# A change to a kernel

A Trainium2 kernel in Tile for eight cores. Each change is traced through the code before it is run; then its result is given, and at the end why.

## The inputs

From the reference program:

~~~python
kernel_name = 'mk_vit_tower_d1_tok_img768_r4_ff21cc'
~~~

The reference program's inputs, by name, type and shape, before any split over the cores:

~~~text
x: bfloat16 [32, 3, 96, 96]
L0_tok_ln_weight: bfloat16 [3840]
L0_tok_ln_bias: bfloat16 [3840]
L0_tok_proj_weight: bfloat16 [192, 3840]
L0_tok_proj_bias: bfloat16 [192]
L0_attn_time_decay: bfloat16 [192]
L0_attn_time_first: bfloat16 [192]
L0_attn_mix_k: bfloat16 [192]
L0_attn_mix_v: bfloat16 [192]
L0_attn_mix_r: bfloat16 [192]
L0_attn_Wk: bfloat16 [192, 192]
L0_attn_Wv: bfloat16 [192, 192]
L0_attn_Wr: bfloat16 [192, 192]
L0_attn_Wo: bfloat16 [192, 192]
L0_ffn_gate_weight: bfloat16 [16, 192]
L0_ffn_Wg: bfloat16 [16, 768, 192]
L0_ffn_Wu: bfloat16 [16, 768, 192]
L0_ffn_Wd: bfloat16 [16, 192, 768]
L0_ffn_Ws_g: bfloat16 [384, 192]
L0_ffn_Ws_u: bfloat16 [384, 192]
L0_ffn_Ws_d: bfloat16 [192, 384]
~~~

## The kernel

This version passes the check below.

~~~python
import numpy as np
import ml_dtypes
import concourse.bass as bass
from concourse import mybir
A = mybir.AluOpType
AF = mybir.ActivationFunctionType
BF = mybir.dt.bfloat16
F32 = mybir.dt.float32
G8 = [list(range(8))]
ROUNDS = 3
SPANS = ((0, 4), (4, 7), (7, 9))
NEG = -1.0e38
AMAX = 41.0
def input_shard_spec():
    c = ("core_a", "core_b", "hbm")
    return {
        "x": (c, None, None, None),
        "L0_tok_proj_weight": (c, None),
        "L0_tok_proj_bias": (c,),
        "L0_ffn_gate_weight": (c, None),
        "L0_ffn_Wg": (c, None, None),
        "L0_ffn_Wu": (c, None, None),
        "L0_ffn_Wd": (c, None, None),
    }
def _early():
    m = np.zeros((6, 18), np.float32)
    m[1:5, 1:17] += 1
    m[1:5, 0:16] += 1
    m[1:5, 2:18] += 1
    m[0:4, 1:17] += 1
    m[2:6, 1:17] += 1
    a = np.zeros((128, 335), np.float32)
    P = np.arange(128)
    a[:, :128] = np.eye(128)
    a[:, 128] = P % 6 != 0
    a[:, 129] = P % 6 != 5
    a[:108, 130] = m.reshape(108)
    a[:, 131:239] = m.reshape(1, 108)
    a[:96, 239:335] = (P[:96, None] % 24) == (np.arange(96)[None, :] % 24)
    return a.astype(ml_dtypes.bfloat16)
def _consts():
    bf = np.zeros((128, 2048), np.float32)
    o = {}
    pos = 0
    def put(name, arr):
        nonlocal pos
        bf[: arr.shape[0], pos : pos + arr.shape[1]] = arr
        o[name] = (pos, arr.shape[1])
        pos += arr.shape[1]
    P = np.arange(128)
    half, R, q = P // 64, (P // 8) % 8, P % 8
    key = R * 16 + half * 8 + q
    put("tri", (key[:, None] < key[None, :]).astype(np.float32))
    put("utri", (key[:, None] >= key[None, :]).astype(np.float32))
    put("s0", np.repeat((P[:, None] < 64).astype(np.float32), 128, 1))
    put("s1", np.repeat((P[:, None] >= 64).astype(np.float32), 128, 1))
    put("blk", ((P[:, None] // 64) == (P[None, :] // 64)).astype(np.float32))
    q16 = half * 8 + q
    for i in range(4):
        put(f"bs{i}", (q16[:, None] + 16 * i == np.arange(64)[None, :]).astype(np.float32))
    for c, (i0, i1) in enumerate(SPANS):
        for hf in range(2):
            o_ = np.arange(16 * (i1 - i0))
            src = (o_ % 8) * 9 + i0 + o_ // 16
            put(f"bb{c}{hf}", (P[:72, None] == src[None, :]) * ((o_ % 16) // 8 == hf)[None, :])
    put("iota", np.tile(np.arange(1, 145, dtype=np.float32)[None], (128, 1)))
    f = np.zeros((128, 32), np.float32)
    f[:, 0] = (P % 64) + 1
    f[0, 1] = 1
    f[64, 2] = 1
    f[:, 3] = P < 64
    f[:, 4] = P >= 64
    f[:96, 8:32] = (P[:96, None] % 24) == np.arange(24)[None, :]
    return bf[:, :pos].astype(ml_dtypes.bfloat16), o, f
def kernel(tc, ins, outs):
    nc = tc.nc
    V, S, PL, PE, SY = nc.vector, nc.scalar, nc.gpsimd, nc.tensor, nc.sync
    cb, co, cf = _consts()
    cb_d = nc.inline_tensor(cb, name="cbf")
    id_d = nc.inline_tensor(_early(), name="idn")
    cf_d = nc.inline_tensor(cf, name="cf32")
    with tc.sbuf_pool(name="sb", bufs=1) as sb, tc.tile_pool(name="ps", bufs=1, space=bass.MemoryType.PSUM) as pp:
        def T(shape, dt, name):
            return sb.tile(shape, dt, name=name)
        nb = [0]
        def bank(shape, dt):
            nb[0] += 1
            return pp.tile(shape, dt, name=f"bank{nb[0]}", tag="bank", bufs=4)
        def dbl(shape, dt):
            nb[0] += 1
            return pp.tile(shape, dt, name=f"dbl{nb[0]}", tag="dbl", bufs=2)
        ms = tc.manual_schedule()
        with ms:
            x = ins["x"]
            W = ins["L0_tok_proj_weight"]
            lnw, lnb = ins["L0_tok_ln_weight"], ins["L0_tok_ln_bias"]
            X = T([72, 18, 96], BF, "X")
            wt = T([96, 960], BF, "wt")
            lt = T([96, 960], BF, "lt")
            lb = T([96, 960], BF, "lb")
            idt = T([128, 335], BF, "idt")
            cbt = T(list(cb.shape), BF, "cbt")
            cft = T([128, 32], F32, "cft")
            pbt = T([128, 24], BF, "pbt")
            eff = T([96, 3, 6, 18], BF, "eff")
            effB = T([96, 3, 6, 18], BF, "effB")
            xw = T([72, 6, 18, 18], BF, "xw")
            eps = T([128, 1], F32, "eps")
            amx = T([128, 1], F32, "amx")
            dz = T([128, 512], BF, "dz")
            V.memset(dz[:], 0.0)
            SY.dma_start(out=wt[:], in_=W[:, :].rearrange("d (g k) -> g d k", g=4))
            S.dma_start(out=lt[:], in_=lnw[:].rearrange("(g k) -> g k", g=4).unsqueeze(1).to_broadcast([4, 24, 960]))
            vec = T([96, 5, 2], BF, "vec")
            for k, (i, nme) in enumerate(((2, "mix_k"), (3, "mix_v"), (4, "mix_r"), (0, "time_decay"), (1, "time_first"))):
                PL.dma_start(out=vec[:, i, :], in_=ins["L0_attn_" + nme][:].rearrange("(a p) -> p a", p=96))
                if k == 0:
                    PL.dma_start(out=X[:, 1:17, :].rearrange("p r w -> p (r w)"), in_=x.rearrange("b c (h p) w -> (b c h) (p w)", p=16))
            V.memset(X[:, 0:18:17, :], 0.0)
            V.memset(eff[:], 0.0)
            V.memset(effB[:], 0.0)
            V.memset(xw[:, 0, :, 0:1], 0.0)
            V.memset(xw[:, 5, :, 17:18], 0.0)
            V.memset(eps[:], 1e-5)
            V.memset(amx[:], AMAX)
            xa = x.rearrange("b c (h p) w -> (b c h) p w", p=16)
            SY.dma_start(out=X[0:71, 17, :], in_=xa[1:72, 0, :])
            S.dma_start(out=X[1:72, 0, :], in_=xa[0:71, 15, :])
            SY.dma_start(out=idt[:], in_=id_d[:])
            S.preload_act_table_set("natural_log_exp_and_others")
            SY.dma_start(out=lb[:], in_=lnb[:].rearrange("(g k) -> g k", g=4).unsqueeze(1).to_broadcast([4, 24, 960]))
            SY.dma_start(out=cft[:], in_=cf_d[:])
            SY.dma_start(out=pbt[:], in_=ins["L0_tok_proj_bias"][:].unsqueeze(0).to_broadcast([128, 24]))
            wn = {}
            for nme in ["Wk", "Wr", "Wv", "Wo"]:
                wn[nme] = T([96, 2, 192], BF, "n" + nme)
                SY.dma_start(out=wn[nme][:], in_=ins["L0_attn_" + nme].rearrange("(a p) c -> p a c", p=96))
            gall = T([128, 2, 192], BF, "gall")
            SY.dma_start(out=cbt[:], in_=cb_d[:])
            SY.dma_start(out=gall[:], in_=ins["L0_ffn_gate_weight"][:, :].unsqueeze(0).to_broadcast([128, 2, 192]))
            def C(name, p=128, a=0, b=None):
                if name == "ident":
                    return idt[:p, a : (128 if b is None else b)]
                s, n = co[name]
                return cbt[:p, s + a : s + (n if b is None else b)]
            dbank = bank([128, 512], F32)
            def warm(n, w=512):
                for _ in range(n):
                    PE.matmul(dbank[:, 0:w], dz[:, 0:128], dz[:, 0:w], start=True, stop=True)
            WT = T([108, 8, 288], BF, "WT")
            W2 = T([72, 8, 24], BF, "W2")
            XTt = T([96, 2, 2, 8, 72], BF, "XT")
            XT = [XTt[:, :, h_] for h_ in range(2)]
            X2 = T([128, 9, 192], BF, "X2")
            NC = 3
            NI = [i1 - i0 for i0, i1 in SPANS]
            Z = [T([128, NI[c], 192], BF, f"Z{c}") for c in range(NC)]
            O = [T([128, NI[c], 192], BF, f"O{c}") for c in range(NC)]
            tw = T([96, 960], BF, "tw")
            xwf = xw[:].rearrange("p w r j -> p w (r j)")
            xT = T([108, 4, 3, 144], BF, "xT")
            xs = T([108, 4, 3, 144], BF, "xs")
            pay = T([108, 288], BF, "pay")
            bpart = T([96, 2], F32, "bpart")
            mb = T([96, 108], BF, "mb")
            junk = T([128, 960], BF, "junk")
            junk2 = T([128, 960], BF, "junk2")
            bpb = T([96, 72], F32, "bpb")
            pay2 = T([72, 24], BF, "pay2")
            st = T([72, 8], F32, "st")
            xh = X[:, 0:18:17, :]
            def window(cp, w):
                a0, a1 = (1 if w == 0 else 0), (17 if w == 5 else 18)
                cp(out=xw[:, w, :, a0:a1], in_=X[:, :, 16 * w - 1 + a0 : 16 * w - 1 + a1])
            warm(12)
            V.tensor_tensor(out=tw[:], in0=wt[:], in1=lt[:], op=A.mult)
            t5 = tw[:].rearrange("p (r j s c) -> p s c r j", r=4, j=16, s=5)
            V.tensor_copy(out=eff[:, :, 1:5, 1:17], in_=t5[:, 0])
            S.copy(out=effB[:, :, 0:4, 1:17], in_=t5[:, 3])
            S.activation(out=junk[:96, :960], in_=tw[:], func=AF.Copy, scale=-1.0 / 3840, accum_out=bpart[:, 0:1])
            w_ = effB[:, :, 2:6, 1:17]
            PL.tensor_tensor(out=w_, in0=w_, in1=t5[:, 4], op=A.add)
            for b, s in ((0, 1), (2, 2)):
                w_ = eff[:, :, 1:5, b : b + 16]
                V.tensor_tensor(out=w_, in0=w_, in1=t5[:, s], op=A.add)
            S.activation(out=mb[:], in_=idt[:96, 131:239], func=AF.Copy, scale=bpart[:, 0:1])
            V.tensor_tensor(out=xh, in0=xh, in1=idt[:72, 128:130].unsqueeze(2).to_broadcast([72, 2, 96]), op=A.mult)
            for w in (0, 1):
                window(S.copy, w)
            for w in (2, 3, 4, 5):
                window(V.tensor_copy, w)
            vf = T([96, 5, 2], F32, "vf")
            om = T([96, 3, 2], F32, "om")
            um = T([96, 2], F32, "um")
            V.tensor_copy(out=vf[:], in_=vec[:])
            V.tensor_scalar(out=om[:], in0=vf[:, 2:5], scalar1=-1.0, scalar2=1.0, op0=A.mult, op1=A.add)
            V.tensor_scalar(out=um[:], in0=vf[:, 1], scalar1=-1.0, scalar2=AMAX, op0=A.mult, op1=A.add)
            psW = bank([108, 3, 96], F32)
            for c in range(3):
                PE.matmul(psW[:, c, :], eff[:, c].rearrange("p r j -> p (r j)"), C("ident", 96, 0, 96), start=True, stop=False)
                PE.matmul(psW[:, c, :], effB[:, c].rearrange("p r j -> p (r j)"), C("ident", 96, 0, 96), start=False, stop=False)
                PE.matmul(psW[:, c, :], mb[:], idt[:96, 239:335], start=False, stop=True)
            V.tensor_copy(out=pay[:], in_=psW[:].rearrange("p c d -> p (c d)"))
            psX = [dbl([108, 2, 1024], BF), bank([108, 1024], BF), dbl([108, 2, 1024], BF), bank([108, 1024], BF)]
            psX = [p[:, 0] if g % 2 == 0 else p for g, p in enumerate(psX)]
            warm(1)
            for g in range(4):
                for w in (2, 3, 4, 5, 0, 1):
                    PE.transpose(psX[g][:, w * 72 : w * 72 + 72], xwf[:, w, g * 72 : g * 72 + 108], C("ident", 72, 0, 72))
            def ev_x(g, cp):
                for c in range(3):
                    iv = psX[g][:, 0:432].rearrange("p (w b c h) -> p c b h w", w=6, b=4, c=3)[:, c]
                    cp(out=xT[:, g, c].rearrange("p (b h w) -> p b h w", b=4, h=6), in_=iv)
            V.tensor_tensor(out=junk2[:96, :960], in0=wt[:], in1=lb[:], op=A.mult)
            ev_x(0, S.copy)
            ev_x(1, V.tensor_copy)
            ev_x(2, S.copy)
            V.tensor_tensor(out=xs[:, 1], in0=xT[:, 1], in1=xT[:, 1], op=A.mult)
            V.tensor_scalar(out=junk2[:96, :960], in0=junk2[:96, :960], scalar1=1.0, scalar2=0.0, op0=A.mult, op1=A.add, accum_out=bpart[:, 1:2])
            V.tensor_copy(out=bpb[:], in_=bpart[:, 1:2].to_broadcast([96, 72]))
            ev_x(3, S.copy)
            pws = [dbl([96, 2, 1024], BF) for _ in range(2)]
            def w_tr(m, nme):
                for ch in range(2):
                    for dh in range(2):
                        o0 = ch * 192 + dh * 96
                        PE.transpose(pws[m // 2][:, m % 2, o0 : o0 + 96], wn[nme][:, dh, ch * 96 : ch * 96 + 96], C("ident", 96, 0, 96))
            w_tr(0, "Wk")
            w_tr(1, "Wv")
            w_tr(2, "Wr")
            w_tr(3, "Wo")
            S.activation(out=xs[:, 0], in_=xT[:, 0], func=AF.Square)
            S.activation(out=xs[:, 2], in_=xT[:, 2], func=AF.Square)
            psS = bank([72, 4], F32)
            def sums(a, src):
                for hf in range(2):
                    for k in range(12):
                        PE.matmul(psS[:, a * 2 + hf : a * 2 + hf + 1], src[:, k // 3, k % 3, hf * 72 : hf * 72 + 72], idt[:108, 130:131], start=k == 0, stop=k == 11)
            sums(0, xT)
            warm(2)
            psB = bank([72, 24], F32)
            PE.matmul(psB[:], bpb[:], cft[:96, 8:32], start=True, stop=True)
            V.tensor_tensor(out=pay2[:], in0=psB[:], in1=pbt[:72, :], op=A.add)
            with tc.collective(replica_groups=G8, shared_outs=[WT[:], W2[:]], sems=2) as cc:
                n = cc.remote_dma_broadcast_einops(WT[:], pay[:], remote_sem=cc.sems[0], repeat="R p f -> S p R f")
                PL.tensor_tensor(out=xs[:, 3], in0=xT[:, 3], in1=xT[:, 3], op=A.mult)
                n2 = cc.remote_dma_broadcast_einops(W2[:], pay2[:], remote_sem=cc.sems[1], repeat="R p f -> S p R f")
                cc.wait_inc(cc.sems[0], n, acquire=[WT[:]])
                cc.wait_inc(cc.sems[1], n2, acquire=[W2[:]])
            AB = T([96, 3, 2, 2, 192], BF, "AB")
            woT = T([96, 2, 192], BF, "woT")
            sums(1, xs)
            def ab_ev(m, j, eng, chs=(0, 1)):
                for ch in chs:
                    pw = pws[j // 2][:, j % 2, ch * 192 : ch * 192 + 192]
                    for k, sc_ in enumerate((vf[:, 2 + m, ch : ch + 1], om[:, m, ch : ch + 1])):
                        if eng is V:
                            V.tensor_scalar(out=AB[:, m, k, ch], in0=pw, scalar1=sc_, scalar2=None, op0=A.mult)
                        else:
                            S.activation(out=AB[:, m, k, ch], in_=pw, func=AF.Copy, scale=sc_)
            ab_ev(0, 0, S)
            V.tensor_scalar(out=st[:, 0:2], in0=psS[:, 0:2], scalar1=1.0 / 3840, scalar2=None, op0=A.mult)
            V.tensor_tensor(out=st[:, 2:4], in0=st[:, 0:2], in1=st[:, 0:2], op=A.mult)
            V.scalar_tensor_tensor(out=st[:, 4:6], in0=psS[:, 2:4], scalar=1.0 / 3840, in1=st[:, 2:4], op0=A.mult, op1=A.subtract)
            S.activation(out=st[:, 6:8], in_=st[:, 4:6], func=AF.Ln, bias=eps[:72])
            S.activation(out=st[:, 6:8], in_=st[:, 6:8], func=AF.Exp, scale=-0.5)
            wgn, wun, wdn = T([128, 2, 3, 2, 192], BF, "wgn"), T([128, 2, 3, 2, 192], BF, "wun"), T([96, 2, 2, 768], BF, "wdn")
            wsg, wsu, wsd = T([128, 3, 192], BF, "wsg"), T([128, 3, 192], BF, "wsu"), T([96, 2, 384], BF, "wsd")
            PL.tensor_copy(out=wsg[:72, 0, 0:1], in_=W2[:, 0, 0:1])
            SY.dma_start(out=wsg[:], in_=ins["L0_ffn_Ws_g"].rearrange("(t p) c -> p t c", p=128))
            SY.dma_start(out=wsu[:], in_=ins["L0_ffn_Ws_u"].rearrange("(t p) c -> p t c", p=128))
            SY.dma_start(out=wsd[:], in_=ins["L0_ffn_Ws_d"].rearrange("(a p) f -> p a f", p=96))
            for e in range(2):
                SY.dma_start(out=wgn[:, e], in_=ins["L0_ffn_Wg"][e].rearrange("(t p u) c -> p t (u c)", p=128, u=2))
                SY.dma_start(out=wun[:, e], in_=ins["L0_ffn_Wu"][e].rearrange("(t p u) c -> p t (u c)", p=128, u=2))
                SY.dma_start(out=wdn[:, e], in_=ins["L0_ffn_Wd"][e].rearrange("(a p) f -> p a f", p=96))
            wdec = T([96, 2], F32, "wdec")
            wseg = T([96, 2, 4, 37], F32, "wseg")
            zT = T([96, 2, 4, 37], BF, "zT")
            S.activation(out=wdec[:], in_=vf[:, 0], func=AF.Exp)
            PL.tensor_scalar(out=wdec[:], in0=wdec[:], scalar1=-1.0, scalar2=None, op0=A.mult)
            PL.tensor_copy(out=wseg[:].rearrange("p a b t -> p a (b t)"), in_=wdec[:].unsqueeze(2).to_broadcast([96, 2, 148]))
            PL.memset(wseg[:, :, :, 0:1], NEG)
            PL.memset(zT[:, :, :, 0:1], 0.0)
            e1s = T([96, 8, 37], F32, "e1s")
            nv = T([96, 8, 37], F32, "nv")
            e2s = T([96, 8, 37], F32, "e2s")
            for t in (e1s, nv, e2s):
                PL.memset(t[:, :, 0:1], 0.0)
            gT = T([96, 2, 128], BF, "gT")
            g2 = T([128, 1], F32, "g2")
            junk3 = T([128, 2, 192], BF, "junk3")
            bnd = T([128, 1], F32, "bnd")
            lo = T([128, ROUNDS + 1, 3], F32, "lo")
            wr = T([128, ROUNDS + 1], F32, "wr")
            thr = T([128, ROUNDS], F32, "thr")
            bas = T([128, ROUNDS], F32, "bas")
            idx1 = cft[:, 0:1]
            twos = T([128, 2, 288], BF, "twos")
            seg = T([128, 4, 9], BF, "seg")
            SL = T([128, 9, 304], BF, "SL")
            oe = T([112, 3, 192], BF, "oe")
            xg = T([96, 2, 304], BF, "xg")
            PL.memset(twos[:], 2.0)
            PL.memset(seg[:], 1.0)
            PL.memset(seg[:, :, 0:1], 0.0)
            PL.memset(SL[:, :, 144:160], 0.0)
            PL.memset(oe[32:64, 1], 0.0)
            PL.memset(xg[:, :, 144:160], 0.0)
            z = T([72, 2, 192], BF, "z1")
            def norm_stats(src, name):
                bs = T([72, 6], F32, name + "bs")
                mv = T([72, 2], F32, name + "mv")
                rs = T([72, 1], F32, name + "rs")
                V.bn_stats(out=bs[:], in_=src)
                return bs, mv, rs
            def norm_aggr(t):
                V.bn_aggr(out=t[1][:], in_=t[0][:])
                S.activation(out=t[2][:], in_=t[1][:, 1:2], func=AF.Ln, bias=eps[:72])
                S.activation(out=t[2][:], in_=t[2][:], func=AF.Exp, scale=-0.5)
            def norm_out(t, src, dst):
                V.tensor_scalar(out=dst, in0=src, scalar1=t[1][:, 0:1], scalar2=t[2][:], op0=A.subtract, op1=A.mult)
            h = T([72, 2, 192], F32, "h")
            fin = []
            psHs = []
            for hf in range(2):
                psH = bank([72, 192], F32)
                for k in range(12):
                    g, c = divmod(k, 3)
                    o = c * 96 + g * 24
                    PE.matmul(psH[:], xT[:, g, c, hf * 72 : hf * 72 + 72], WT[:, :, o : o + 24], start=k == 0, stop=k == 11)
                psHs.append(psH)
            pg = bank([96, 2, 2, 128], BF)
            for ch in range(2):
                for e in range(2):
                    PE.transpose(pg[:, ch, e], gall[:, e, ch * 96 : ch * 96 + 96], C("ident"))
            wgT, wuT = T([96, 2, 2, 6, 128], BF, "wgT"), T([96, 2, 2, 6, 128], BF, "wuT")
            wdT = T([128, 2, 6, 192], BF, "wdT")
            wsgT, wsuT, wsdT = T([96, 2, 384], BF, "wsgT"), T([96, 2, 384], BF, "wsuT"), T([128, 3, 192], BF, "wsdT")
            def unit_s(k, cp):
                src, dst = ((wsg, wsgT), (wsu, wsuT))[k]
                p = ubank([96, 2, 384], BF)
                for ch in range(2):
                    for t in range(3):
                        PE.transpose(p[:, ch, t * 128 : t * 128 + 128], src[:, t, ch * 96 : ch * 96 + 96], C("ident"))
                cp(out=dst[:], in_=p[:])
            def unit_sd(cp):
                p = ubank([128, 3, 192], BF)
                for t in range(3):
                    for dh in range(2):
                        PE.transpose(p[:, t, dh * 96 : dh * 96 + 96], wsd[:, dh, t * 128 : t * 128 + 128], C("ident", 96, 0, 96))
                cp(out=wsdT[:], in_=p[:])
            def unit_gu(e, k, ch, cp):
                src, dst = ((wgn, wgT), (wun, wuT))[k]
                p = ubank([96, 6, 128], BF)
                for t in range(6):
                    PE.transpose(p[:, t], src[:, e, t // 2, t % 2, ch * 96 : ch * 96 + 96], C("ident"))
                cp(out=dst[:, e, ch], in_=p[:])
            def unit_d(e, t3, cp):
                p = ubank([128, 3, 192], BF)
                for t in range(3):
                    for dh in range(2):
                        tt = t3 * 3 + t
                        f0 = (tt // 2) * 256 + tt % 2
                        PE.transpose(p[:, t, dh * 96 : dh * 96 + 96], wdn[:, e, dh, f0 : f0 + 255 : 2], C("ident", 96, 0, 96))
                cp(out=wdT[:, e, t3 * 3 : t3 * 3 + 3], in_=p[:])
            VC, SC = V.tensor_copy, S.copy
            def ubank(shape, dt):
                return ub[0](shape, dt)
            def udbl(shape, dt):
                n = int(np.prod(shape[1:]))
                t = dbl([shape[0], 2, 1024], BF)
                v = t[:, 0, 0:n]
                if len(shape) == 3:
                    v = v.rearrange("p (a b) -> p a b", a=shape[1])
                return v
            ub = [udbl]
            def mk_h(hf):
                hv = h[:, hf].rearrange("p (r d) -> p r d", r=8)
                V.scalar_tensor_tensor(out=hv, in0=psHs[hf][:].rearrange("p (r d) -> p r d", r=8), scalar=st[:, 6 + hf : 7 + hf], in1=W2[:], op0=A.mult, op1=A.add)
            def mk_z(hf):
                pz = bank([96, 2, 72], BF)
                for ch in range(2):
                    PE.transpose(pz[:, ch], z[:, hf, ch * 96 : ch * 96 + 96], C("ident", 72, 0, 72))
                (SC, VC)[hf](out=zT[:, :, hf * 2 : hf * 2 + 2, 1:37], in_=pz[:].rearrange("p a (b t) -> p a b t", b=2))
            pend = []
            def later(out, in_):
                pend.append((out, in_))
            def flush(cp, n=1):
                for _ in range(n):
                    o_, i_ = pend.pop(0)
                    cp(out=o_, in_=i_)
            unit_s(0, later)
            ab_ev(2, 2, S)
            ab_ev(1, 1, S, (0,))
            mk_h(0)
            n10 = norm_stats(h[:, 0], "n10")
            ab_ev(1, 1, V, (1,))
            mk_h(1)
            norm_aggr(n10)
            n11 = norm_stats(h[:, 1], "n11")
            norm_aggr(n11)
            norm_out(n10, h[:, 0], z[:, 0])
            norm_out(n11, h[:, 1], z[:, 1])
            mk_z(0)
            mk_z(1)
            for e in range(2):
                S.copy(out=gT[:, :, e * 64 : e * 64 + 64], in_=pg[:, :, e, 0:64])
            for ch in range(2):
                S.copy(out=woT[:, ch], in_=pws[1][:, 1, ch * 192 : ch * 192 + 192])
            pk = bank([96, 8, 37], F32)
            pv = bank([96, 8, 37], F32)
            pr = bank([96, 8, 36], F32)
            V.memset(pk[:, :, 0:1], NEG)
            V.memset(pv[:, :, 0:1], 0.0)
            for m, pt in ((0, pk), (2, pr), (1, pv)):
                for dh in range(2):
                    o = pt[:, dh * 4 : dh * 4 + 4, 1:37] if m < 2 else pt[:, dh * 4 : dh * 4 + 4, :]
                    for n in range(4):
                        ch, ab = divmod(n, 2)
                        PE.matmul(o, AB[:, m, ab, ch, dh * 96 : dh * 96 + 96], zT[:, ch, :, 1 - ab : 37 - ab], start=n == 0, stop=n == 3)
            unit_s(1, later)
            flush(SC)
            unit_sd(later)
            V.scalar_tensor_tensor(out=junk3[:], in0=gall[:], scalar=1.0, in1=gall[:], op0=A.mult, op1=A.mult, accum_out=g2[:])
            S.activation(out=bnd[:], in_=g2[:], func=AF.Ln, scale=192.0 * 1.05, bias=eps[:])
            S.activation(out=bnd[:], in_=bnd[:], func=AF.Exp, scale=0.5)
            mx = T([96, 8, 37], F32, "mx")
            def fl(t):
                return t[:].rearrange("p a t -> p (a t)")
            vS = T([96, 8, 37], F32, "vS")
            er = T([96, 8, 36], F32, "er")
            S.activation(out=er[:], in_=pr[:], func=AF.Relu, bias=amx[:96, 0:1])
            S.copy(out=vS[:], in_=pv[:])
            wsf = wseg[:].rearrange("p a b t -> p (a b t)")
            for dh in range(2):
                sl = slice(dh * 148, dh * 148 + 148)
                V.tensor_tensor_scan(out=fl(mx)[:, sl], data0=wsf[:, sl], data1=fl(pk)[:, sl], initial=0.0, op0=A.add, op1=A.max)
            cur, prv = mx[:, :, 1:37], mx[:, :, 0:36]
            kk, vv = pk[:, :, 1:37], vS[:, :, 1:37]
            def D(name):
                return T([96, 8, 36], F32, name)
            d1, d2, d3, q, qv, dq, s_ = D("d1"), D("d2"), D("d3"), D("q"), D("qv"), D("dq"), D("s_")
            V.tensor_tensor(out=d1[:], in0=prv, in1=cur, op=A.subtract)
            for ch in range(2):
                S.activation(out=e1s[:, ch * 4 : ch * 4 + 4, 1:37], in_=d1[:, ch * 4 : ch * 4 + 4], func=AF.Exp, bias=wdec[:, ch : ch + 1])
            V.tensor_tensor(out=d2[:], in0=kk, in1=cur, op=A.subtract)
            S.activation(out=e2s[:, :, 1:37], in_=d2[:], func=AF.Exp)
            V.tensor_tensor(out=d3[:], in0=kk, in1=prv, op=A.subtract)
            for ch in range(2):
                V.tensor_scalar(out=d3[:, ch * 4 : ch * 4 + 4], in0=d3[:, ch * 4 : ch * 4 + 4], scalar1=um[:, ch : ch + 1], scalar2=None, op0=A.min)
            PL.tensor_tensor(out=nv[:, :, 1:37], in0=e2s[:, :, 1:37], in1=vv, op=A.mult)
            for ch in range(2):
                S.activation(out=q[:, ch * 4 : ch * 4 + 4], in_=d3[:, ch * 4 : ch * 4 + 4], func=AF.Exp, bias=vf[:, 1, ch : ch + 1])
            num = T([96, 8, 37], F32, "num")
            den = T([96, 8, 37], F32, "den")
            V.tensor_tensor_scan(out=fl(den), data0=fl(e1s), data1=fl(e2s), initial=0.0, op0=A.mult, op1=A.add)
            PL.tensor_tensor(out=qv[:], in0=q[:], in1=vv, op=A.mult)
            S.activation(out=er[:], in_=er[:], func=AF.Exp, scale=-1.0, bias=amx[:96, 0:1])
            S.activation(out=er[:], in_=er[:], func=AF.Ln, bias=1.0)
            PL.tensor_scalar(out=lo[:, 0], in0=bnd[:].to_broadcast([128, 3]), scalar1=-1.0, scalar2=None, op0=A.mult)
            for r in range(ROUNDS):
                PL.tensor_scalar(out=wr[:, r : r + 1], in0=bnd[:], scalar1=2.0 / 65.0 ** (r + 1), scalar2=None, op0=A.mult)
            for r, dst in ((0, thr), (1, bas)):
                PL.tensor_scalar(out=dst[:, r : r + 1], in0=idx1, scalar1=wr[:, r : r + 1], scalar2=lo[:, 0, 0:1], op0=A.mult, op1=A.add)
            V.tensor_tensor(out=dq[:], in0=den[:, :, 0:36], in1=q[:], op=A.add)
            S.activation(out=s_[:], in_=dq[:], func=AF.Ln)
            V.tensor_tensor_scan(out=fl(num), data0=fl(e1s), data1=fl(nv), initial=0.0, op0=A.mult, op1=A.add)
            flush(SC)
            unit_gu(0, 0, 0, later)
            V.tensor_tensor(out=s_[:], in0=s_[:], in1=er[:], op=A.add)
            S.activation(out=s_[:], in_=s_[:], func=AF.Exp, scale=-1.0)
            V.tensor_tensor(out=qv[:], in0=qv[:], in1=num[:, :, 0:36], op=A.add)
            flush(SC)
            rw = T([96, 2, 144], BF, "rw")
            h2 = T([72, 2, 192], F32, "h2")
            h2b = T([72, 2, 192], BF, "h2b")
            x2 = T([72, 2, 192], BF, "x2")
            x2T = [T([96, 2, 72], BF, f"x2T{hf}") for hf in range(2)]
            V.tensor_tensor(out=rw[:].rearrange("p a (b t) -> p (a b) t", b=4), in0=qv[:], in1=s_[:], op=A.mult)
            pos_ = [bank([72, 192], F32) for _ in range(2)]
            for hf in range(2):
                for ch in range(2):
                    PE.matmul(pos_[hf][:], rw[:, ch, hf * 72 : hf * 72 + 72], woT[:, ch], start=ch == 0, stop=ch == 1)
            for hf in range(2):
                V.tensor_tensor(out=h2[:, hf], in0=pos_[hf][:], in1=h[:, hf], op=A.add)
            flush(SC)
            unit_gu(0, 0, 1, later)
            unit_gu(0, 1, 0, later)
            warm(2)
            warm(1, 176)
            n20 = norm_stats(h2[:, 0], "n20")
            n21 = norm_stats(h2[:, 1], "n21")
            norm_aggr(n20)
            norm_aggr(n21)
            norm_out(n20, h2[:, 0], x2[:, 0])
            norm_out(n21, h2[:, 1], x2[:, 1])
            PL.tensor_copy(out=h2b[:], in_=h2[:])
            S.preload_act_table_set("silu_and_others")
            for hf in range(2):
                pz = bank([96, 2, 72], BF)
                for ch in range(2):
                    PE.transpose(pz[:, ch], x2[:, hf, ch * 96 : ch * 96 + 96], C("ident", 72, 0, 72))
                warm(1, 256)
                VC(out=x2T[hf][:], in_=pz[:])
            with tc.collective(replica_groups=G8, shared_outs=[XT[0], XT[1], X2[:]], sems=3) as cc:
                n = [cc.remote_dma_broadcast_einops(XT[hf], x2T[hf][:], remote_sem=cc.sems[hf], repeat="R p a t -> S p a R t") for hf in range(2)]
                n2 = 0
                for hf in range(2):
                    n2 += cc.remote_dma_broadcast_einops(X2[hf * 64 : hf * 64 + 64], x2[:, hf], remote_sem=cc.sems[2], repeat="R (q i) d -> S (R q) i d", sizes={"q": 8})
                for hf in range(2):
                    cc.wait_inc(cc.sems[hf], n[hf], acquire=[XT[hf]])
                cc.wait_inc(cc.sems[2], n2, acquire=[X2[:]])
            ash = T([128, 3, 144], BF, "ash")
            sgt = T([128, 3, 144], BF, "sgt")
            base = T([72, 2, 192], BF, "base")
            def shared_up():
                pgs, pus = bank([128, 3, 144], F32), bank([128, 3, 144], F32)
                for t in range(3):
                    for p, w in ((pgs, wsgT), (pus, wsuT)):
                        for hf in range(2):
                            for ch in range(2):
                                PE.matmul(p[:, t, hf * 72 : hf * 72 + 72], w[:, ch, t * 128 : t * 128 + 128], x2T[hf][:, ch], start=ch == 0, stop=ch == 1)
                S.activation(out=sgt[:], in_=pgs[:], func=AF.Silu)
                return lambda: V.tensor_tensor(out=ash[:], in0=sgt[:], in1=pus[:], op=A.mult)
            def shared_down():
                psh = bank([72, 2, 192], F32)
                for hf in range(2):
                    for t in range(3):
                        PE.matmul(psh[:, hf], ash[:, t, hf * 72 : hf * 72 + 72], wsdT[:, t], start=t == 0, stop=False)
                    PE.matmul(psh[:, hf], C("ident", 72, 0, 72), h2b[:, hf], start=False, stop=True)
                pend.append((base[:], psh[:]))
            up = shared_up()
            flush(VC)
            flush(VC)
            up()
            ub[0] = bank
            pls = [dbl([128, 2, 512], F32) for _ in range(2)]
            for hf in range(2):
                for k in range(2):
                    for ch in range(2):
                        PE.matmul(pls[hf][:, k, 0:288], gT[:, ch], XT[hf][:, ch, k * 4 : k * 4 + 4].rearrange("p r t -> p (r t)"), start=ch == 0, stop=ch == 1)
            unit_gu(0, 1, 1, later)
            sa = T([128, ROUNDS], F32, "sa")
            cd = T([128, ROUNDS], F32, "cd")
            ind = T([128, ROUNDS], BF, "ind")
            jd = T([128, 2, 288], BF, "jd")
            ja = T([128, 2, 288], BF, "ja")
            hl = T([128, 2, 2], F32, "hl")
            col = T([128, 2, 9], F32, "col")
            pc = bank([128, 9, 2], F32)
            def score_col():
                for i in range(9):
                    for ch in range(2):
                        lhs = XTt[:, ch].rearrange("p h r (q i) -> p i (h r q)", i=9)[:, i]
                        PE.matmul(pc[:, i], lhs, gT[:, ch].rearrange("p (e j) -> p e j", e=2)[:, :, 0], start=ch == 0, stop=ch == 1)
            score_col()
            lo4 = T([128, 2, 2], F32, "lo4")
            for r in range(ROUNDS):
                r1 = slice(r, r + 1)
                n1 = slice(r + 1, r + 2)
                S.activation(out=ja[:], in_=pls[1][:, :, 0:288], func=AF.Sign, bias=thr[:, r1], scale=-1.0, accum_out=sa[:, r1])
                V.scalar_tensor_tensor(out=jd[:], in0=pls[0][:, :, 0:288], scalar=thr[:, r1], in1=twos[:], op0=A.is_ge, op1=A.mult, accum_out=cd[:, r1])
                if r == 1:
                    S.copy(out=col[:], in_=pc[:].rearrange("p i e -> p e i"))
                flush(SC, len(pend))
                if 0 < r and r + 1 < ROUNDS:
                    PL.tensor_scalar(out=bas[:, n1], in0=idx1, scalar1=wr[:, n1], scalar2=lo[:, r, 0:1], op0=A.mult, op1=A.add)
                elif r + 1 == ROUNDS:
                    PL.tensor_scalar(out=lo4[:, 0], in0=lo[:, r, 1:3], scalar1=wr[:, r1], scalar2=None, op0=A.add)
                    PL.tensor_copy(out=lo4[:, 1], in_=lo[:, r, 1:3])
                V.tensor_scalar(out=ind[:, r1], in0=sa[:, r1], scalar1=cd[:, r1], scalar2=288.0, op0=A.subtract, op1=A.is_le)
                pj = bank([128, 3], F32)
                for k, nme in enumerate(("blk", "s0", "s1")):
                    PE.matmul(pj[:, k : k + 1], C(nme), ind[:, r1], start=True, stop=True)
                if r + 1 < ROUNDS:
                    V.scalar_tensor_tensor(out=thr[:, n1], in0=pj[:, 0:1], scalar=wr[:, r1], in1=bas[:, n1], op0=A.mult, op1=A.add)
                    V.scalar_tensor_tensor(out=lo[:, n1], in0=pj[:].unsqueeze(1), scalar=wr[:, r1], in1=lo[:, r1], op0=A.mult, op1=A.add)
                else:
                    V.scalar_tensor_tensor(out=hl[:], in0=pj[:, 1:3].unsqueeze(1).to_broadcast([128, 2, 2]), scalar=wr[:, r1], in1=lo4[:], op0=A.mult, op1=A.add)
                if r == 0:
                    unit_d(0, 0, later)
                    warm(2)
                elif r == 1:
                    shared_down()
                    unit_d(0, 1, later)
                else:
                    unit_gu(1, 0, 0, SC)
                    warm(1)
            mk = T([128, 2, 2, 9], BF, "mk")
            for m in range(2):
                V.tensor_tensor(out=mk[:, m], in0=col[:], in1=hl[:, m].unsqueeze(2).to_broadcast([128, 2, 9]), op=A.is_ge)
            inc = T([128, 2, 2, 9], BF, "inc")
            inc2 = T([128, 2, 2, 9], BF, "inc2")
            V.tensor_tensor_scan(out=inc[:].rearrange("p m e i -> p (m e i)"), data0=seg[:].rearrange("p m i -> p (m i)"), data1=mk[:].rearrange("p m e i -> p (m e i)"), initial=0.0, op0=A.mult, op1=A.add)
            pt4 = bank([128, 2, 2], F32)
            PE.matmul(pt4[:, 0], C("tri"), inc[:, 0, :, 8], start=True, stop=True)
            PE.matmul(pt4[:, 1], C("tri"), inc[:, 1, :, 8], start=True, stop=False)
            PE.matmul(pt4[:, 1], C("utri"), inc[:, 0, :, 8], start=False, stop=True)
            PL.tensor_copy(out=inc2[:, 0], in_=inc[:, 0])
            V.tensor_tensor(out=inc2[:, 1], in0=inc[:, 1], in1=inc[:, 0], op=A.subtract)
            V.tensor_tensor(out=mk[:, 1], in0=mk[:, 1], in1=mk[:, 0], op=A.subtract)
            pos4 = T([128, 2, 2, 9], F32, "pos4")
            pos = T([128, 2, 9], F32, "pos")
            V.tensor_tensor(out=pos4[:].rearrange("p m e i -> p (m e) i"), in0=inc2[:].rearrange("p m e i -> p (m e) i"), in1=pt4[:].rearrange("p m e -> p (m e)").unsqueeze(2).to_broadcast([128, 4, 9]), op=A.add)
            V.tensor_tensor(out=pos4[:], in0=pos4[:], in1=mk[:], op=A.mult)
            V.tensor_tensor(out=pos[:], in0=pos4[:, 0], in1=pos4[:, 1], op=A.add)
            unit_gu(1, 0, 1, later)
            ab = T([128, 2, 144], BF, "ab")
            def slot(eng, e, i):
                eng.tensor_scalar(out=SL[:, i, e * 160 : e * 160 + 144], in0=C("iota"), scalar1=pos[:, e, i : i + 1], scalar2=None, op0=A.is_equal)
            for i in range(7):
                slot(V, 0, i)
            for k, (e, i) in enumerate(((0, 7), (0, 8))):
                S.activation(out=ab[:, k], in_=C("iota"), func=AF.Abs, scale=-1.0, bias=pos[:, e, i : i + 1])
                if k % 2:
                    S.activation(out=SL[:, i - 1 : i + 1, e * 160 : e * 160 + 144], in_=ab[:, k - 1 : k + 1], func=AF.Relu, scale=-1.0, bias=1.0)
                    flush(SC, len(pend))
            for i in range(6, 9):
                slot(PL, 1, i)
            for i in range(6):
                slot(V, 1, i)
            act = T([128, 2, 6, 144], BF, "act")
            sg = T([128, 2, 6, 144], BF, "sg")
            sc = T([112, 3, 2], F32, "sc")
            SB = T([112, 3, 9, 128], BF, "SB")
            chunks = ((0, 96), (96, 112), (208, 96))
            def gather(e):
                ps = [bank([96, 144], F32) for _ in range(2)]
                for n, i in enumerate((6, 0, 7, 1, 2, 3, 8, 4, 5) if e else range(9)):
                    for ch in range(2):
                        PE.matmul(ps[ch][:], X2[:, i, ch * 96 : ch * 96 + 96], SL[:, i, e * 160 : e * 160 + 144], start=n == 0, stop=n == 8)
                for ch in range(2):
                    (SC, VC)[ch](out=xg[:, ch, e * 160 : e * 160 + 144], in_=ps[ch][:])
            def ffn_up(e, fh):
                gu = dbl([128, 2, 512], F32)
                pG, pU = (gu[:, k, 0:432].rearrange("p (t s) -> p t s", t=3) for k in range(2))
                for p, w in ((pG, wgT), (pU, wuT)):
                    for t in range(3):
                        for ch in range(2):
                            PE.matmul(p[:, t], w[:, e, ch, fh * 3 + t], xg[:, ch, e * 160 : e * 160 + 144], start=ch == 0, stop=ch == 1)
                S.activation(out=sg[:, e, fh * 3 : fh * 3 + 3], in_=pG, func=AF.Silu)
                V.tensor_tensor(out=act[:, e, fh * 3 : fh * 3 + 3], in0=sg[:, e, fh * 3 : fh * 3 + 3], in1=pU, op=A.mult)
            def back(k, i0, i1, cp):
                c0, cn = chunks[k]
                p = bank([112, 5, 128], BF)
                for i in range(i0, i1):
                    PE.transpose(p[:cn, i - i0], SL[:, i, c0 : c0 + cn], C("ident"))
                cp(out=SB[:cn, k, i0:i1], in_=p[:cn, : i1 - i0])
            parts = ((0, 0, 0, 96, 0), (1, 0, 96, 144, 0), (1, 1, 0, 48, 64), (2, 1, 48, 144, 0))
            def down(j, pd):
                k, e, s0, s1, p0 = parts[j]
                n = s1 - s0
                for t in range(6):
                    PE.matmul(pd[p0 : p0 + n], act[:, e, t, s0:s1], wdT[:, e, t], start=t == 0, stop=t == 5)
            def scale(j, pd):
                k, e, s0, s1, p0 = parts[j]
                n = s1 - s0
                src, dst, sca = pd[p0 : p0 + n], oe[p0 : p0 + n, k], sc[p0 : p0 + n, k, e : e + 1]
                if j % 2:
                    S.activation(out=dst, in_=src, func=AF.Copy, scale=sca)
                else:
                    V.tensor_scalar(out=dst, in0=src, scalar1=sca, scalar2=None, op0=A.mult)
            def pdn(j):
                pd = bank([112, 192], F32) if j == 0 else dbl([112, 2, 512], F32)[:, 0, 0:192]
                down(j, pd)
                scale(j, pd)
            def pdn12():
                pd = dbl([112, 2, 512], F32)
                for t in range(6):
                    for j in (1, 2):
                        k, e, s0, s1, p0 = parts[j]
                        PE.matmul(pd[p0 : p0 + 48, j - 1, 0:192], act[:, e, t, s0:s1], wdT[:, e, t], start=t == 0, stop=t == 5)
                scale(1, pd[:, 0, 0:192])
                scale(2, pd[:, 1, 0:192])
            gather(0)
            gather(1)
            ffn_up(0, 0)
            unit_gu(1, 1, 0, SC)
            ffn_up(0, 1)
            unit_gu(1, 1, 1, VC)
            unit_d(1, 0, SC)
            psc = bank([112, 3, 2], F32)
            for k, (c0, cn) in enumerate(chunks):
                for ch in range(2):
                    PE.matmul(psc[:cn, k], xg[:, ch, c0 : c0 + cn], gT[:, ch].rearrange("p (e j) -> p e j", e=2)[:, :, 0], start=ch == 0, stop=ch == 1)
            S.activation(out=sc[:96], in_=psc[:96], func=AF.Tanh, scale=0.5)
            S.activation(out=sc[96:112, 1], in_=psc[96:112, 1], func=AF.Tanh, scale=0.5)
            for k, (c0, cn) in enumerate(chunks):
                PL.tensor_scalar(out=sc[:cn, k], in0=sc[:cn, k], scalar1=0.5, scalar2=0.5, op0=A.mult, op1=A.add)
            back(0, 0, 5, VC)
            ffn_up(1, 0)
            unit_d(1, 1, SC)
            pdn(0)
            ffn_up(1, 1)
            back(0, 5, 9, VC)
            back(1, 0, 5, SC)
            pdn12()
            pdn(3)
            back(1, 5, 9, VC)
            back(2, 0, 5, SC)
            back(2, 5, 9, VC)
            Y = [T([128, NI[c], 192], BF, f"Y{c}") for c in range(NC)]
            F = [T([16 * NI[c], 192], BF, f"F{c}") for c in range(NC)]
            outf = outs[0][:].rearrange("b t d -> (b t) d").rearrange("(p i) d -> p i d", i=9)
            with tc.collective(replica_groups=G8, shared_outs=[z_[:] for z_ in Z] + [o_[:] for o_ in O], sems=2 * NC) as cc:
                ns = []
                for c in range(NC):
                    na = (NI[c] + 1) // 2
                    pa, pb = bank([128, na, 192], F32), bank([128, NI[c] - na, 192], F32)
                    for i in range(NI[c]):
                        p = pa[:, i] if i < na else pb[:, i - na]
                        for k, (c0, cn) in enumerate(chunks):
                            PE.matmul(p, SB[:cn, k, SPANS[c][0] + i], oe[:cn, k], start=k == 0, stop=k == 2)
                    V.tensor_copy(out=Y[c][:, :na], in_=pa[:])
                    S.copy(out=Y[c][:, na:], in_=pb[:])
                    n = 0
                    for hf in range(2):
                        n += cc.remote_dma_broadcast_einops(Z[c][hf * 64 : hf * 64 + 64], Y[c][hf * 64 : hf * 64 + 64], remote_sem=cc.sems[c], rearrange="R (S q) i d -> S (R q) i d")
                    ns.append(n)
                for c in range(NC):
                    m = 16 * NI[c]
                    pq = dbl([64, 2, 512], F32)[:m, 0, 0:192]
                    for hf in range(2):
                        PE.matmul(pq, C(f"bb{c}{hf}", 72), base[:, hf], start=hf == 0, stop=False)
                    cc.wait_inc(cc.sems[c], ns[c], acquire=[Z[c][:]])
                    for i in range(NI[c]):
                        PE.matmul(pq, C(f"bs{i}")[:, :m], Z[c][:, i], start=False, stop=i == NI[c] - 1)
                    S.copy(out=F[c][:], in_=pq)
                    n = cc.remote_dma_broadcast_einops(O[c][:], F[c][:], remote_sem=cc.sems[NC + c], repeat="R (i q) d -> S (R q) i d", sizes={"i": NI[c]})
                    ns.append(n)
                for c in range(NC):
                    cc.wait_inc(cc.sems[NC + c], ns[NC + c], acquire=[O[c][:]])
                    SY.dma_start(out=outf[:, SPANS[c][0] : SPANS[c][1]], in_=O[c][:])
~~~

## The check

Each version is built for the chip and then run in the instruction-level simulator with its race detector on. The run must end, and the outputs must be finite and agree with the reference within bounds. A version can fail by a data race, a semaphore race, a deadlock, NaN or inf, wrong values, a read of memory that it has not written, or a refusal by the build. The simulator fills memory that was never written with NaN and refuses most reads of bytes that still belong to an earlier tile. Tile gives a tile its slot at its first write; tiles of one tag take their slots in the order in which the code first writes them, while other ready work may be reordered; a deadlock over slots is found when the kernel is built. The race detector takes semaphore waits and drains, with what follows from them, as order. Queue order serves between TensorE's matmuls and transposes, except in the row-tile case below; on another engine it does not order a compute instruction's write after an earlier compute instruction's read, whatever the distance. It also counts as data races, when nothing orders them, two engines on one PSUM bank and 32-partition quadrant, reads included; two matmuls from different row tiles of one tiling mode into one bank and quadrant; and two Pool instructions in which different Q7 cores both read or both write the same 16 partitions, the cores being counted from each operand's start partition. A wait on an engine's compute instruction covers its earlier compute instructions. Most reads of SBUF or PSUM bytes last written under another tensor's name are refused, padding included.

## Change 1, to the kernel above

~~~diff
--- before.py
+++ after.py
@@ -216,9 +216,10 @@
             ev_x(1, V.tensor_copy)
             ev_x(2, S.copy)
             V.tensor_tensor(out=xs[:, 1], in0=xT[:, 1], in1=xT[:, 1], op=A.mult)
+            ev_x(3, S.copy)
+            V.tensor_tensor(out=xs[:, 3], in0=xT[:, 3], in1=xT[:, 3], op=A.mult)
             V.tensor_scalar(out=junk2[:96, :960], in0=junk2[:96, :960], scalar1=1.0, scalar2=0.0, op0=A.mult, op1=A.add, accum_out=bpart[:, 1:2])
             V.tensor_copy(out=bpb[:], in_=bpart[:, 1:2].to_broadcast([96, 72]))
-            ev_x(3, S.copy)
             pws = [dbl([96, 2, 1024], BF) for _ in range(2)]
             def w_tr(m, nme):
                 for ch in range(2):
@@ -234,26 +235,26 @@
             psS = bank([72, 4], F32)
             def sums(a, src):
                 for hf in range(2):
-                    for k in range(12):
-                        PE.matmul(psS[:, a * 2 + hf : a * 2 + hf + 1], src[:, k // 3, k % 3, hf * 72 : hf * 72 + 72], idt[:108, 130:131], start=k == 0, stop=k == 11)
+                    for n_, g in enumerate((1, 0, 3, 2)):
+                        for c in range(3):
+                            PE.matmul(psS[:, a * 2 + hf : a * 2 + hf + 1], src[:, g, c, hf * 72 : hf * 72 + 72], idt[:108, 130:131], start=n_ + c == 0, stop=n_ == 3 and c == 2)
             sums(0, xT)
-            warm(2)
             psB = bank([72, 24], F32)
+            sums(1, xs)
             PE.matmul(psB[:], bpb[:], cft[:96, 8:32], start=True, stop=True)
             V.tensor_tensor(out=pay2[:], in0=psB[:], in1=pbt[:72, :], op=A.add)
             with tc.collective(replica_groups=G8, shared_outs=[WT[:], W2[:]], sems=2) as cc:
                 n = cc.remote_dma_broadcast_einops(WT[:], pay[:], remote_sem=cc.sems[0], repeat="R p f -> S p R f")
-                PL.tensor_tensor(out=xs[:, 3], in0=xT[:, 3], in1=xT[:, 3], op=A.mult)
                 n2 = cc.remote_dma_broadcast_einops(W2[:], pay2[:], remote_sem=cc.sems[1], repeat="R p f -> S p R f")
                 cc.wait_inc(cc.sems[0], n, acquire=[WT[:]])
                 cc.wait_inc(cc.sems[1], n2, acquire=[W2[:]])
             AB = T([96, 3, 2, 2, 192], BF, "AB")
             woT = T([96, 2, 192], BF, "woT")
-            sums(1, xs)
-            def ab_ev(m, j, eng, chs=(0, 1)):
+            def ab_ev(m, j, eng, chs=(0, 1), ks=(0, 1)):
                 for ch in chs:
                     pw = pws[j // 2][:, j % 2, ch * 192 : ch * 192 + 192]
-                    for k, sc_ in enumerate((vf[:, 2 + m, ch : ch + 1], om[:, m, ch : ch + 1])):
+                    for k in ks:
+                        sc_ = (vf[:, 2 + m, ch : ch + 1], om[:, m, ch : ch + 1])[k]
                         if eng is V:
                             V.tensor_scalar(out=AB[:, m, k, ch], in0=pw, scalar1=sc_, scalar2=None, op0=A.mult)
                         else:
@@ -390,20 +391,20 @@
                 for _ in range(n):
                     o_, i_ = pend.pop(0)
                     cp(out=o_, in_=i_)
-            unit_s(0, later)
             ab_ev(2, 2, S)
-            ab_ev(1, 1, S, (0,))
             mk_h(0)
             n10 = norm_stats(h[:, 0], "n10")
-            ab_ev(1, 1, V, (1,))
             mk_h(1)
             norm_aggr(n10)
             n11 = norm_stats(h[:, 1], "n11")
             norm_aggr(n11)
+            ab_ev(1, 1, V, (0,), (0,))
             norm_out(n10, h[:, 0], z[:, 0])
+            ab_ev(1, 1, V, (0,), (1,))
             norm_out(n11, h[:, 1], z[:, 1])
             mk_z(0)
             mk_z(1)
+            ab_ev(1, 1, S, (1,))
             for e in range(2):
                 S.copy(out=gT[:, :, e * 64 : e * 64 + 64], in_=pg[:, :, e, 0:64])
             for ch in range(2):
@@ -419,6 +420,7 @@
                     for n in range(4):
                         ch, ab = divmod(n, 2)
                         PE.matmul(o, AB[:, m, ab, ch, dh * 96 : dh * 96 + 96], zT[:, ch, :, 1 - ab : 37 - ab], start=n == 0, stop=n == 3)
+            unit_s(0, later)
             unit_s(1, later)
             flush(SC)
             unit_sd(later)
@@ -467,6 +469,7 @@
             S.activation(out=s_[:], in_=dq[:], func=AF.Ln)
             V.tensor_tensor_scan(out=fl(num), data0=fl(e1s), data1=fl(nv), initial=0.0, op0=A.mult, op1=A.add)
             flush(SC)
+            warm(2)
             unit_gu(0, 0, 0, later)
             V.tensor_tensor(out=s_[:], in0=s_[:], in1=er[:], op=A.add)
             S.activation(out=s_[:], in_=s_[:], func=AF.Exp, scale=-1.0)
@@ -487,8 +490,6 @@
             flush(SC)
             unit_gu(0, 0, 1, later)
             unit_gu(0, 1, 0, later)
-            warm(2)
-            warm(1, 176)
             n20 = norm_stats(h2[:, 0], "n20")
             n21 = norm_stats(h2[:, 1], "n21")
             norm_aggr(n20)
@@ -496,12 +497,12 @@
             norm_out(n20, h2[:, 0], x2[:, 0])
             norm_out(n21, h2[:, 1], x2[:, 1])
             PL.tensor_copy(out=h2b[:], in_=h2[:])
+            flush(SC)
             S.preload_act_table_set("silu_and_others")
             for hf in range(2):
                 pz = bank([96, 2, 72], BF)
                 for ch in range(2):
                     PE.transpose(pz[:, ch], x2[:, hf, ch * 96 : ch * 96 + 96], C("ident", 72, 0, 72))
-                warm(1, 256)
                 VC(out=x2T[hf][:], in_=pz[:])
             with tc.collective(replica_groups=G8, shared_outs=[XT[0], XT[1], X2[:]], sems=3) as cc:
                 n = [cc.remote_dma_broadcast_einops(XT[hf], x2T[hf][:], remote_sem=cc.sems[hf], repeat="R p a t -> S p a R t") for hf in range(2)]
@@ -532,15 +533,16 @@
                 pend.append((base[:], psh[:]))
             up = shared_up()
             flush(VC)
-            flush(VC)
+            unit_gu(0, 1, 1, VC)
+            ub[0] = bank
+            unit_d(0, 0, SC)
             up()
-            ub[0] = bank
             pls = [dbl([128, 2, 512], F32) for _ in range(2)]
             for hf in range(2):
                 for k in range(2):
                     for ch in range(2):
                         PE.matmul(pls[hf][:, k, 0:288], gT[:, ch], XT[hf][:, ch, k * 4 : k * 4 + 4].rearrange("p r t -> p (r t)"), start=ch == 0, stop=ch == 1)
-            unit_gu(0, 1, 1, later)
+            unit_gu(1, 0, 0, later)
             sa = T([128, ROUNDS], F32, "sa")
             cd = T([128, ROUNDS], F32, "cd")
             ind = T([128, ROUNDS], BF, "ind")
@@ -579,13 +581,13 @@
                 else:
                     V.scalar_tensor_tensor(out=hl[:], in0=pj[:, 1:3].unsqueeze(1).to_broadcast([128, 2, 2]), scalar=wr[:, r1], in1=lo4[:], op0=A.mult, op1=A.add)
                 if r == 0:
-                    unit_d(0, 0, later)
+                    unit_gu(1, 0, 1, later)
                     warm(2)
                 elif r == 1:
                     shared_down()
                     unit_d(0, 1, later)
                 else:
-                    unit_gu(1, 0, 0, SC)
+                    unit_d(1, 0, SC)
                     warm(1)
             mk = T([128, 2, 2, 9], BF, "mk")
             for m in range(2):
@@ -605,7 +607,7 @@
             V.tensor_tensor(out=pos4[:].rearrange("p m e i -> p (m e) i"), in0=inc2[:].rearrange("p m e i -> p (m e) i"), in1=pt4[:].rearrange("p m e -> p (m e)").unsqueeze(2).to_broadcast([128, 4, 9]), op=A.add)
             V.tensor_tensor(out=pos4[:], in0=pos4[:], in1=mk[:], op=A.mult)
             V.tensor_tensor(out=pos[:], in0=pos4[:, 0], in1=pos4[:, 1], op=A.add)
-            unit_gu(1, 0, 1, later)
+            unit_gu(1, 1, 0, later)
             ab = T([128, 2, 144], BF, "ab")
             def slot(eng, e, i):
                 eng.tensor_scalar(out=SL[:, i, e * 160 : e * 160 + 144], in0=C("iota"), scalar1=pos[:, e, i : i + 1], scalar2=None, op0=A.is_equal)
@@ -676,10 +678,8 @@
             gather(0)
             gather(1)
             ffn_up(0, 0)
-            unit_gu(1, 1, 0, SC)
+            unit_gu(1, 1, 1, SC)
             ffn_up(0, 1)
-            unit_gu(1, 1, 1, VC)
-            unit_d(1, 0, SC)
             psc = bank([112, 3, 2], F32)
             for k, (c0, cn) in enumerate(chunks):
                 for ch in range(2):
~~~

### Trace

1. The hunks, in order.
 - `ev_x(3, S.copy)` moves ahead of the V junk2 reduction. `xs[:, 3]` is now computed on V.
 - `sums` runs g in the order (1, 0, 3, 2). `warm(2)` is dropped. `sums(1, xs)` moves before the psB matmul. The Pool product leaves the collective. `ab_ev` gains `ks`.
 - `unit_s(0, later)` moves behind the pk/pr/pv matmuls. The `ab_ev(1,1,...)` calls are split: V for ch 0, S for ch 1 after `mk_z(1)`.
 - `warm(2)` goes before `unit_gu(0,0,0)`; the later `warm(2)`, `warm(1,176)` and `warm(1,256)` go. A `flush(SC)` is added before the silu preload, and one `flush(VC)` goes.
 - `unit_gu(0,1,1, VC)` and `unit_d(0,0, SC)` sit around `ub[0] = bank`. Later units are renumbered: (1,0,0), (1,0,1), d(1,0), (1,1,0), (1,1,1).

2. xs and xT. Does V's `xs[:, 3]` read xT group 3 before it is written? `ev_x(3, S.copy)` stands directly above it, so Tile makes V wait for the three S copies. S needs `psX[3]`, whose transposes precede everything here on PE. S runs ev_x(0), (2), (3) and then the Squares, none of which waits for the new V work. All four xs slices therefore have a writer: 0 and 2 on S, 1 and 3 on V. The operands are bf16 SBUF tiles from partition 0, legal on V. The removed Pool instruction had only `sums(1, xs)` as consumer, and no wait for the two broadcasts went with it.

3. `sums` flags. First trip: n_=0, g=1, c=0 gives `n_ + c == 0`, so start is true. At n_=0, c=1 the sum is 1, false; at n_=1, c=0 it is 1, false. Last trip: n_=3, g=2, c=2 gives stop. Twelve matmuls result, each (g, c) once, with one start. Does a start of a later column harm an earlier one in this bank? The Trainium skill's PSUM page says that first_mm clears bits over the bank and not data; each column's group is finished before the next begins, so no partial sum is overwritten. The four columns stand when V reads `psS[:, 0:2]` and `psS[:, 2:4]`.

4. psB and psS slots. Could `sums(1)` ahead of psB form a cycle? dbank holds one bank slot until the last warm at r=2, leaving three. psW, psX1 and psX3 take those; psS needs one of their releases (pay copy or ev_x), and psB the next. All these reads come earlier in program order. `sums(1)` waits on xs only, and xs waits for nothing from psB or pay2. psH0, psH1 and pg then reuse slots freed by ev_x, pay2 and the st reads, also earlier. No cycle appears.

5. `ab_ev` coverage. m=0: S, both ch, both k. m=2: the same. m=1: ch 0 k=0 on V, ch 0 k=1 on V, ch 1 with both k on S. With `ks` defaulting to (0,1) and `[k]` indexing the pair, AB is complete, and the pv matmuls follow all of it. V and S both read the Wv bank `pws[0][:, 1]`: can the reads collide? They belong to one tensor, and Tile's same-bank tracking serialises two engines; S's reads follow V's in the trace. V's ab_ev precedes its norm_out steps and needs only pws and vf/om. S reaches ab_ev after `mk_z(0)`, which needs norm_out(n10) on V and the PE transpose, both before. A straight chain.

6. The dbl tag, two slots, by first write: psX0, psX2, pws0, pws1, s0, s1, sd, gu000, gu001, gu010, gu011, pls0, pls1.
 - s0: pws0's last read is ab_ev(1,1,S), earlier. s1: pws1's last read is the woT copy, earlier.
 - sd needs s0 out: the `flush(SC)` between s1 and sd pops s0. pend is then [s1, sd].
 - The flush after the num scan pops s1, so gu000 may write; the next flush pops sd, and the one after h2 pops gu000. pend is empty.
 - gu001 and gu010 take those two slots. The new `flush(SC)` pops gu001, and `flush(VC)` pops gu010. pend is empty again.
 - gu011 is direct with VC in a freed slot. pls0 and pls1 find both free.
 Every release is earlier in program order than the write that needs it, and each flush finds an entry to pop.

7. Bank tag around `unit_d(0,0, SC)`. dbank, pgs and pus hold three; the fourth was left by pos_/pz tiles whose V reads are past. unit_d is `[128, 3, 192]` bf16, 1152 bytes, within a bank. Does `up()` after unit_gu's V copy block something? pus stays until up(); PE's unit_d does not need it, and V's gu011 copy depends on PE transposes already queued. S: Silu, then the wdT copy. gu100 then takes a freed slot, and pc another.

8. The rounds. r=0: `flush(SC, len(pend))` empties gu100, then pj, and gu101 is left pending. r=1: flush empties it; col is copied out of pc; pj, psh and d01 follow, leaving [base, d01]. With dbank, at most psh, d01 and one pj are live: four. r=2: both are flushed before pj; unit_d(1,0, SC) evacuates at once. gu110 is pending until the flush at k=1 of the slot loop. Each swapped unit fills one bank, gu being `[96, 6, 128]` bf16 at 1536 bytes.

9. Weight coverage. gu: 000, 001, 010, 011, 100, 101, 110, 111, each once. d: 00 before pls, 01 at r=1, 10 at r=2, 11 after ffn_up(1,0). ffn_up(0,0) reads wgT/wuT of e=0, written well before. gu111 is copied before ffn_up(1,0). pdn(0) needs wdT of e=0, present. pdn12 and pdn(3) read e=1, with d11 before them. shared_up reads wsgT and wsuT, both flushed; wsdT is flushed before shared_down. Their sources wgn, wun and wdn are loaded by the SY DMAs, which PE awaits through Tile.

10. Remaining edits. The added S.copy before the silu preload is a Copy; the Trainium skill's ScalarE page says that copy sits in every table set. The moved warms write dbank from PE alone, reading the zeroed dz. The last warm is still at r=2, so dbank's lifetime is unchanged. No remote semaphore count or acquire is altered.

11. Forecast. The riskiest new access is unit_s(0) writing the dbl slot of pws0; it is closed by `ab_ev(1, 1, S, (1,))` standing before it, with `flush(SC)` ahead of unit_sd. Nothing found leads to a fault; a pass is expected.

Verdict before the run: it passes the check (chance of passing: 91 in 100).

### Result

The version passed the check.

## Why change 1 passed

A near version deadlocked:

~~~text
concourse.bass_interp.DeadlockException: Deadlock detected!
Tile dbl14_441 (needed by I-442, InstMatmult from kernel.py::346) is waiting for a slot of tag 'dbl' of pool 'ps' (bufs=2); all of that tag's slots are held by dbl7_263, dbl8_264.
If the tiles on a line above must be live at the same time, raise bufs= for their tag or give some of them another tag.
Core 0, ins I-443, InstMatmult from kernel.py::346 deadlocked waiting for instruction I-442, InstMatmult from kernel.py::346 to start in instruction I-443
Core 0, ins I-444, InstMatmult from kernel.py::346 deadlocked waiting for instruction I-443, InstMatmult from kernel.py::346 to start in instruction I-444
[cut]
~~~

From that version to this one:

~~~diff
--- before.py
+++ after.py
@@ -392,5 +392,4 @@
                     o_, i_ = pend.pop(0)
                     cp(out=o_, in_=i_)
-            unit_s(0, later)
             ab_ev(2, 2, S)
             mk_h(0)
@@ -422,4 +421,5 @@
                         ch, ab = divmod(n, 2)
                         PE.matmul(o, AB[:, m, ab, ch, dh * 96 : dh * 96 + 96], zT[:, ch, :, 1 - ab : 37 - ab], start=n == 0, stop=n == 3)
+            unit_s(0, later)
             unit_s(1, later)
             flush(SC)
~~~

The easiest place to break was the first "dbl" tile after `pws`. The change moves the last reads of `pws[0]` later: `ab_ev(1, 1, S, (1,))` now stands behind `mk_z(0)` and `mk_z(1)`. The last read of `pws[1]`, the `woT` copy on S, stands behind them too. With two slots for the tag, the next "dbl" tile is that of `unit_s(0, later)`.

In the near version that call stood before `ab_ev(2, 2, S)`. Its PE transposes waited for a slot. S could release one only after the `mk_z(0)` copy of `pz`, and the transposes into `pz` stood behind `unit_s(0)` on PE. PE waited for S and S for PE.

The message says dbl14_441 waits while dbl7_263 and dbl8_264 hold both slots. Counting calls of `bank` and `dbl`, 7 and 8 are the two `pws` tiles and 14 is the first `unit_s` tile.

Here `unit_s(0, later)` follows the pk/pr/pv matmuls, so PE issues the `pz` transposes first and S reaches both releases. The kernel before the change had the early call safely, because both `ab_ev(1, 1, ...)` calls stood ahead of `mk_z`. The slot rule comes from the stated check and the message. Tile finds this while building, so the near version gave no program.

On a chip. No chip run of this version is shown, and a pass in the simulator leaves that open.

The trace in hindsight. The forecast was right. Step 6, restated in step 11, decided it: the last reads of both `pws` tiles stand before `unit_s(0)` and `unit_s(1)`. It noted release order but did not write out the PE–S cycle through `mk_z(0)` that the near version ran into.

Step 5 is false in "V's ab_ev precedes its norm_out steps": the k=1 call stands after `norm_out(n10, ...)` and before `norm_out(n11, ...)`; only k=0 precedes both. The conclusion stands, since neither call waits on PE work behind `unit_s`.

The pass settles the slot order on both tags and the bank-sharing doubt in step 5, for the simulator.

To carry over. In a `manual_schedule` region, when the last reads of the tiles that hold all slots of a PSUM tag move behind an evacuation that needs PE, check that the next tile of that tag is not first written on PE ahead of the transposes feeding that evacuation.
